# A change to a kernel

A Trainium2 kernel in raw Bass. Each change is traced through the code before it is run; then its result is given, and at the end why.

## The inputs

From the reference program:

~~~python
kernel_name = 'mk_recurrent_d2_jaxref_r8_3e0e69'
~~~

The reference program's inputs, by name, type and shape:

~~~text
L0_attn_x: float32 [8, 512, 128]
L0_attn_Wq: float32 [128, 128]
L0_attn_bq: float32 [128]
L0_attn_Wk: float32 [128, 128]
L0_attn_bk: float32 [128]
L0_attn_Wv: float32 [128, 128]
L0_attn_bv: float32 [128]
L0_attn_Wo: float32 [128, 128]
L0_attn_bo: float32 [128]
L0_ffn_ln_w: float32 [128]
L0_ffn_ln_b: float32 [128]
L0_ffn_router_w: float32 [128, 8]
L0_ffn_gate_w: float32 [8, 128, 256]
L0_ffn_up_w: float32 [8, 128, 256]
L0_ffn_down_w: float32 [8, 256, 128]
L0_ffn_sh_gate: float32 [128, 256]
L0_ffn_sh_up: float32 [128, 256]
L0_ffn_sh_down: float32 [256, 128]
L1_attn_W_in: float32 [128, 256]
L1_attn_conv_w: float32 [256, 1, 4]
L1_attn_conv_b: float32 [256]
L1_attn_W_x: float32 [256, 40]
L1_attn_W_dt: float32 [8, 256]
L1_attn_b_dt: float32 [256]
L1_attn_A_log: float32 [256, 16]
L1_attn_D: float32 [256]
L1_attn_W_out: float32 [256, 128]
L1_ffn_w_gate: int32 [384, 128]
L1_ffn_w_up: int32 [384, 128]
L1_ffn_w_down: int32 [128, 384]
~~~

## The kernel

This version passes the check below. Parts that the changes do not touch are left out, as marked.

~~~python
import concourse.bass as bass
from concourse import mybir
from contextlib import ExitStack
def attention_moe_mamba_ffn(nc, t, out):
    fp32 = mybir.dt.float32
    i32 = mybir.dt.int32
    u32 = mybir.dt.uint32
    ALU = mybir.AluOpType
    ACT = mybir.ActivationFunctionType
    X = mybir.AxisListType.X
    ds = bass.ds
    P = 128
    NB, L, D = t["x"].shape
    TPB = L // P
    NT = NB * TPB
# ... lines 16 to 21 left out
    KH = DI // P
# ... lines 23 to 31 left out
    with ctx:
        def sb(name, shape, dt=fp32):
            return ctx.enter_context(nc.sbuf_tensor(name, shape, dt))
        def sem(name):
            return ctx.enter_context(nc.semaphore(name))
# ... lines 37 to 50 left out
        psum = ctx.enter_context(nc.psum_tensor("psum", [P, 8, 512], fp32))
# ... lines 52 to 90 left out
        s_passed = sem("waits_passed")
        def alone(eng):
            eng.sem_inc(s_passed, 1)
        s_w = sem("weights_loaded")
        s_we = sem("attention_and_expert_weights_loaded")
        s_lw = sem("layer1_weights_loaded")
        s_x = [sem(f"x_loaded_{i}") for i in range(NB)]
        s_amin = sem("p4_A_bounded")
        s_aexp = sem("p4_A_exp")
# ... lines 100 to 113 left out
        with ExitStack() as ph:
# ... lines 115 to 130 left out
            first = sb1("first", [P, NT])
# ... lines 132 to 142 left out
            S = {n: sem("p1_" + n) for n in
                 ("xn", "z", "xT_ps", "zT_ps", "xnT", "nfT", "vo_ps", "vo", "logit_ps", "top", "half", "score",
                  "nf_ps", "xs")}
            s_dve = sem("p1_dve_step")
            s_var = sem("p1_variance_ready")
            s_std = sem("p1_std_ready")
            s_eps = sem("p1_eps_set")
            s_rs = sem("p1_rstd_ready")
            s_zero = sem("p1_zeros_ready")
            s_zd = sem("p1_slots_zeroed")
            s_ids = sem("p1_row_numbers_ready")
            s_ones = sem("p1_bv_ones")
            s_bvb = sem("p1_bv_broadcast")
            s_wvo = sem("p1_wvo_ps")
            s_wvo_sb = sem("p1_wvo_sb")
            s_vob = sem("p1_vo_bias_ready")
            s_oh = sem("p2_onehot_ready")
            s_cnt = sem("p2_counts_ps")
# ... lines 161 to 168 left out
            def _(sp):
                for b in range(NB):
                    sp.dma_start(x_all[:, b * TPB:(b + 1) * TPB, :],
                                 t["x"][b].rearrange("(j p) d -> p j d", p=P)).then_inc(s_x[b], 16)
                sp.wait_ge(s_w, 16 * 12)
                for dst, src in [(WqT[:, :], t["WqT"]), (WkT[:, :], t["WkT"]),
# ... lines 175 to 180 left out
                    sp.dma_start(dst, src).then_inc(s_we, 16)
                sp.wait_ge(s_ids, 1)
                z4 = xs_dram.rearrange("(a p r) d -> a p (r d)", a=4, p=P)
                for a in range(4):
                    sp.dma_start(z4[a], zeros[:, :, :].rearrange("p r e -> p (r e)")).then_inc(s_zd, 16)
                sp.wait_ge(s_zd, 64)
# ... lines 187 to 253 left out
            def _(act):
# ... lines 255 to 265 left out
                def turned_z(b):
                    act.wait_ge(S["zT_ps"], b + 1)
                    nc.scalar.activation(nfT_all[:, b * L:(b + 1) * L], bank[bZ[b % 2]], ACT.Identity,
                                         bias=cols[:, 3:4], scale=cols[:, 2:3]).then_inc(S["nfT"], 1)
# ... lines 270 to 282 left out
                nc.scalar.activation(std[:, 0, :], sumsq[:, :], ACT.Sqrt, bias=eps[:, 0:1], scale=1.0 / D)\
# ... lines 284 to 287 left out
                nc.scalar.activation(std[:, 1, :], tmp[:, :], ACT.Sqrt, bias=eps[:, 0:1], scale=1.0 / D)\
# ... lines 289 to 300 left out
            def _(dve):
# ... lines 302 to 384 left out
                link(nc.vector.tensor_reduce(first[:, :], eq[:, :, :], X, ALU.min))
                link(nc.vector.tensor_tensor(onehot[:, :, :], first[:, None, :].to_broadcast([P, NE, NT]),
# ... lines 387 to 416 left out
        with ExitStack() as ph:
# ... lines 418 to 437 left out
            S = {n: sem("p3_" + n) for n in names}
            s_sc = sem("p3_scattered")
            s_cr = sem("p3_credits_given")
            def at(b, n, c):
                return (b + 1) * names[n] + c
# ... lines 443 to 452 left out
            E = {n: sem("p4_" + n) for n in ("xT_ps", "xT", "gu_ps", "th", "ha", "hm", "hT_ps", "hT", "y_ps", "y")}
            s_in = [sem(f"p4_slots_loaded_{i}") for i in range(XN)]
            s_out = [sem(f"p4_rows_sent_{i}") for i in range(UN)]
# ... lines 456 to 461 left out
            def _(sp):
                kh = "(h p) a -> p h a"
                with nc.allow_non_contiguous_dma("columns of small vectors"):
                    for dst, src in [(W_in[:, :], t["W_in"]),
# ... lines 466 to 472 left out
                        sp.dma_start(dst, src).then_inc(s_lw, 16)
                sp.wait_ge(S["k_ps"], at(NB - 1, "k_ps", 1))
                sp.wait_ge(s_sc, NT * 16)
                for u in range(XN):
                    sp.dma_start(xs_t[:, u, :], slots(xs_dram, u)).then_inc(s_in[u], 16)
                sp.wait_ge(S["shg_ps"], at(NB - 1, "shg_ps", KI))
                sp.dma_start(taps_b, t["conv_w"].rearrange("c k -> (c k)").rearrange("(a n) -> a n", a=1)
                             .to_broadcast([P, TAPS * DI])).then_inc(s_lw, 16)
                for dst, src in [(wi[:, 0:HID], t["wg"]), (wi[:, HID:2 * HID], t["wu"]),
                                 (wi[:, 2 * HID:3 * HID].rearrange("p (k d) -> p k d", d=D),
                                  t["wd"].rearrange("(k p) d -> p k d", p=P))]:
                    sp.dma_start(dst, src).then_inc(s_lw, 16)
                for u in range(SLOT_TILES - XN):
                    sp.wait_ge(E["xT_ps"], u + 1)
                    sp.wait_ge(s_out[u % UN], 16 * (u // UN + 1))
                    sp.dma_start(xs_t[:, u % XN, :], slots(xs_dram, u + XN)).then_inc(s_in[u % XN], 16)
# ... lines 489 to 505 left out
            def _(pe):
# ... lines 507 to 529 left out
                    def w(n, c):
                        pe.wait_ge(S[n], at(b, n, c))
# ... lines 532 to 593 left out
                def up(u):
# ... lines 595 to 599 left out
                    alone(pe)
                    nc.tensor.matmul(bank[2 + u % 2], xT[:, u % 2, :], gud_flat[:, ds(expert[u], 2 * I)],
                                     start=True, stop=True).then_inc(E["gu_ps"], 1)
                def turn_h(u):
# ... lines 604 to 606 left out
                    elif u == 1:
# ... lines 608 to 614 left out
                def dn(u):
# ... lines 616 to 618 left out
                    elif u == 1:
                        pe.wait_ge(S["res"], at(NB - 1, "res", 1))
                    alone(pe)
# ... lines 622 to 644 left out
            def _(act):
                def keys(b):
                    act.wait_ge(S["k_ps"], at(b, "k_ps", 1))
                    act.wait_ge(S["s_ps"], at(b, "s_ps", 0))
                    nc.scalar.activation(k_w[:, :], bank[6], ACT.Identity, bias=cols[:, 1:2]).then_inc(S["k_sb"], 1)
# ... lines 650 to 659 left out
                def round_(b, more):
                    def w(n, c):
                        act.wait_ge(S[n], at(b, n, c))
                    def probs(j):
# ... lines 664 to 667 left out
                        nc.scalar.activation(PR[:, j % 2, :], W[:, j % 2, :], ACT.Exp, bias=nbias[:, j:j + 1],
# ... lines 669 to 729 left out
            def _(dve):
# ... lines 731 to 744 left out
                def round_(b, first, more):
                    def w(n, c):
                        dve.wait_ge(S[n], at(b, n, c))
# ... lines 748 to 779 left out
                    if not first:
                        inverse(b - 1)
                    shared(0)
                    if not first:
# ... lines 784 to 816 left out
                def layer1_weights(k):
# ... lines 818 to 821 left out
                    elif k < 5:
# ... lines 823 to 826 left out
                    elif k < 7:
                        h = k - 5
                        nc.vector.tensor_scalar(W_outD[:, h, :], W_out[:, h, :], Dcol[:, h:h + 1], None, ALU.mult)
                    elif k < 10:
                        m = slice((k - 7) * 2 * P, (k - 6) * 2 * P)
                        nc.vector.tensor_scalar(wgu[:, m], wi[:, m], DEQUANT, None, ALU.mult)
                    elif k == 10:
                        nc.vector.tensor_scalar(wd[:, :, :].rearrange("p k d -> p (k d)"), wi[:, 2 * HID:3 * HID],
                                                0.5 * DEQUANT, None, ALU.mult)
                    elif k == 11:
# ... lines 837 to 844 left out
        with ExitStack() as ph:
# ... lines 846 to 849 left out
            RA = 2
            ON_ACT = (5, 7, 9, 15)
            ON_DVE = tuple(n for n in range(NS) if n not in ON_ACT)
            Bbc = attn_all[:, :, :].rearrange("p j d -> p (j d)").rearrange("p (n l) -> p n l", l=L)
            Bbc2 = nf_all[:, :, :].rearrange("p j d -> p (j d)").rearrange("p (n l) -> p n l", l=L)
            def B_pair(q):
                half = Bbc2 if q < NP // 2 else Bbc
                m = (2 * q) % (NS // 2)
                return half[:, m:m + 2, :]
            hring = xnT_all[:, :].rearrange("p (r n l) -> p r n l", n=2, l=L)
            dbx = nfT_all[:, :].rearrange("p (r n l) -> p r n l", n=2, l=L)
            dA = psum[:, 0:2 * RA, :].rearrange("p (r n) l -> p r n l", n=2)
            tc_ = sb6("tconv", [P, KH, L])
            xv = sb6("xv", [P, KH, L])
            tf = sb6("tf", [P, L])
            fa = sb6("fa", [P, L])
            hff = sb6("hff", [P, KF, L])
            ssmT = sb6("ssmT", [P, L])
            Cc = sb6("Cc", [P, 2, TPB, NS])
            tg = sb6("tg", [P, L])
            G1 = sb6("G1", [P, 2, L])
            ab = sb6("ab", [P, KH, L])
            rl = sb6("rl", [P, KH, L])
            lg = sb6("lg", [P, KH, L])
            e1 = sb6("e1", [P, KH, L])
            delta = sb6("delta", [P, 2, KH, L])
            du = sb6("du", [P, 2, KH, L])
            acc = sb6("acc", [P, 2, TPB, D])
            skip_sb = sb6("skip_sb", [P, 2, TPB, D])
            ts = sb6("ts", [P, len(ON_ACT), TPB, D])
            accP = sb6("accP", [P, TPB, D])
            ow = sb6("ow", [P, TPB, D])
            GROUPS = ((0,), (1, 2), (3, 4, 5, 6, 7))
            mean1 = sb6("mean1", [P, NT])
            var1 = sb6("var1", [P, NT])
            tmp1 = sb6("tmp1", [P, NT])
            std1 = sb6("std1", [P, NT])
            rs1 = sb6("rs1", [P, NT])
            eps1 = sb6("eps1", [P, 1])
            over = xnT_all[:, :]
            g_w = over[:, 4 * L:6 * L].rearrange("p (r l) -> p r l", l=L)
            sg = over[:, 6 * L:8 * L].rearrange("p (r l) -> p r l", l=L)
            xn1 = ts
            F = {n: sem("p5_" + n) for n in ("col", "si", "sg", "x1", "bn", "mv", "var", "std", "rs", "xn", "xT_ps", "xT")}
            s_moe = [sem(f"p5_gathered_{i}") for i in range(2)]
            s_set = sem("p6_zeros_set")
# ... lines 896 to 901 stand in the diff
                     "ts": len(ON_ACT), "accP": len(ON_ACT),
                     "dA": 2 * NP, "dbx": 2 * NP, "scan": 2 * NP, "G": NS, "acc": len(ON_DVE) * TPB, "os": 1, "og": 1, "ow": 1}
            S = {n: sem("p6_" + n) for n in names}
            def at(b, n, c):
                return (b + 2) * names[n] + c
            bM, Gb = (4, 5), (6, 7)
            def drained(eng, b, n):
                if n < 0:
                    b, n = b - 1, n + NS
                if n in ON_ACT:
                    eng.wait_ge(S["ts"], at(b, "ts", ON_ACT.index(n) + 1))
                else:
                    eng.wait_ge(S["acc"], at(b, "acc", (ON_DVE.index(n) + 1) * TPB))
            def rounds(eng, round_):
                round_(-1, 1, scan=False, prep=True, ahead=True, end=False)
                round_(0, 0, scan=True, prep=True, ahead=True, end=False)
                with eng.Fori(0, (NB - 4) // 2) as r:
                    round_(r * 2 + 1, 1, scan=True, prep=True, ahead=True, end=True)
                    round_(r * 2 + 2, 0, scan=True, prep=True, ahead=True, end=True)
                round_(NB - 3, 1, scan=True, prep=True, ahead=True, end=True)
                round_(NB - 2, 0, scan=True, prep=True, ahead=False, end=True)
                round_(NB - 1, 1, scan=True, prep=False, ahead=False, end=True)
                round_(NB, 0, scan=False, prep=False, ahead=False, end=True)
            block = ph.enter_context(nc.Block())
            @block.sync
            def _(sp):
                def round_(b, p, scan, prep, ahead, end):
                    if prep:
                        sp.wait_ge(S["ssm"], at(b + 1, "ssm", 1))
                        alone(sp)
                        sp.dma_start(bt_dram[ds(b + 1, 1)].rearrange("a n l -> (a n) l"), ssmT[RDT:RDT + NS, :])\
                            .then_inc(s_bst, 16)
                    if end:
                        sp.wait_ge(S["ow"], at(b - 1, "ow", 1))
                        alone(sp)
                        sp.dma_start(out[ds(b - 1, 1)].rearrange("a (j p) d -> p (a j) d", p=P), ow[:, :, :])\
                            .then_inc(s_o, 16)
                    if prep:
                        sp.wait_ge(s_bst, (b + 3) * 16)
                        alone(sp)
                        for q in range(NP):
                            if not scan and q == NP // 2:
                                sp.wait_ge(F["sg"], NB)
                            sp.wait_ge(S["dbx"], at(b, "dbx", 2 * q + 2))
                            alone(sp)
                            sp.dma_start(B_pair(q), bt_dram[ds(b + 1, 1), 2 * q:2 * q + 2, :].to_broadcast([P, 2, L]))\
                                .then_inc(s_bld[q], 16)
                rounds(sp, round_)
                sp.wait_ge(s_o, 16 * (NB + 1))
            @block.gpsimd
            def _(pool):
                for n, per in names.items():
                    pool.sem_inc(S[n], 2 * per)
                pool.sem_inc(s_bst, 16)
                pool.sem_inc(s_o, 16)
                for b in range(NB):
                    if b >= 2:
                        pool.wait_ge(s_moe[b % 2], 16 * (b // 2))
                    pool.dma_start(res_all[:, b * TPB:(b + 1) * TPB, :],
                                   moe_dram[b * L:(b + 1) * L, :].rearrange("(j p) d -> p j d", p=P),
                                   accum_op=ALU.add).then_inc(s_moe[b % 2], 16)
                def round_(b, p, scan, prep, ahead, end):
                    def w(n, c):
                        pool.wait_ge(S[n], at(b + 1, n, c))
                    def sum_scaled(c, i):
                        pool.wait_ge(S["ts"], at(c, "ts", i + 1))
                        pool.wait_ge(S["accP"], at(c, "accP", i if i > 1 else 0))
                        if i == 1:
                            pool.wait_ge(S["og"], at(c - 1, "og", 1))
                        nc.gpsimd.tensor_tensor(accP[:, :, :], ts[:, 0, :, :] if i == 1 else accP[:, :, :],
                                                ts[:, i, :, :], ALU.add).then_inc(S["accP"], 2 if i == 1 else 1)
                    def output():
                        pool.wait_ge(S["acc"], at(b - 1, "acc", len(ON_DVE) * TPB))
                        pool.wait_ge(S["accP"], at(b - 1, "accP", len(ON_ACT)))
                        pool.wait_ge(s_o, b * 16)
                        nc.gpsimd.tensor_tensor(ow[:, :, :], acc[:, 1 - p, :, :], accP[:, :, :], ALU.add)\
                            .then_inc(S["os"], 1)
                        pool.wait_ge(S["os"], at(b - 1, "os", 1))
                        pool.wait_ge(S["G1"], at(b - 1, "G1", 1))
                        nc.gpsimd.tensor_tensor(ow[:, :, :], ow[:, :, :],
                                                G1[:, 1 - p, :].rearrange("p (j d) -> p j d", d=D),
                                                ALU.mult).then_inc(S["og"], 1)
                        pool.wait_ge(S["og"], at(b - 1, "og", 1))
                        nc.gpsimd.tensor_tensor(ow[:, :, :], ow[:, :, :], x_all[:, ds((b - 1) * TPB, TPB), :], ALU.add)\
                            .then_inc(S["ow"], 1)
# ... lines 987 to 1008 stand in the diff
                            .then_inc(S["du"], 1)
                    if scan:
                        pool.wait_ge(S["du"], at(b, "du", 1))
                        for q in range(NP):
                            if q == 1 and end:
                                sum_scaled(b - 1, 2)
# ... lines 1015 to 1027 stand in the diff
                                i = 2 * q + h
                                pool.wait_ge(S["scan"], at(b, "scan", i + 1 - R))
                                nc.gpsimd.tensor_tensor(dbx[:, i % R, :, :], B_pair(q),
                                                        du[:, p, h:h + 1, :].to_broadcast([P, 2, L]), ALU.mult)\
                                    .then_inc(S["dbx"], 1)
                        if prep:
                            drives()
                    elif end:
                        sum_scaled(b - 1, 2)
                        sum_scaled(b - 1, 3)
                        output()
                rounds(pool, round_)
            @block.tensor
            def _(pe):
                def mm(o, l, r, start=True, stop=True):
                    return nc.tensor.matmul(o, l, r, start=start, stop=stop)
                def x_in(c, h):
                    if h == 0:
                        pe.wait_ge(S["hf"], at(c - 1, "hf", 0))
                    else:
                        pe.wait_ge(S["G1"], at(c - 1, "G1", 0))
                    for d in range(TAPS):
                        ins = mm(bank[bM[h]][:, d:L], W_taps[:, TAPS - 1 - d, h * P:(h + 1) * P],
                                 xn1T_all[:, ds(c * L, L - d)], d == 0, d == TAPS - 1)
                    ins.then_inc(S["xv_ps"], 1)
                def round_(b, p, scan, prep, ahead, end):
                    bS, bC, bD = (bM[1], bM[1], bM) if scan else (0, 1, (2, 3))
                    def w(n, c):
                        pe.wait_ge(S[n], at(b + 1, n, c))
                    def project(n):
                        if not scan:
                            return
                        q = n // 2
                        pe.wait_ge(S["scan"], at(b, "scan", 2 * q + 2))
                        drained(pe, b, n - 2)
                        for j in range(TPB):
                            for h in range(KH):
                                ins = mm(bank[Gb[n % 2]][:, j * P:(j + 1) * P],
                                         hring[:, (2 * q + h) % R, n % 2, j * P:(j + 1) * P], W_out[:, h, :],
                                         h == 0, h == KH - 1)
                        ins.then_inc(S["G"], 1)
                    def ffn_up(k):
                        if prep:
                            w("rl", KH)
                        else:
                            pe.wait_ge(S["G1"], at(b, "G1", 0))
                        pe.wait_ge(S["hf"], at(b, "hf", k))
                        mm(bank[bM[0]], wgu[:, k * P:(k + 1) * P], xn1T_all[:, ds(b * L, L)])
                        mm(bank[bM[1]], wgu[:, HID + k * P:HID + (k + 1) * P], xn1T_all[:, ds(b * L, L)])\
                            .then_inc(S["ff_ps"], 1)
                    def ssm():
                        w("xv", KH)
                        for h in range(KH):
                            ins = mm(bank[bM[0]][0:RX, :], W_x[:, h, :], xv[:, h, :], h == 0, h == KH - 1)
                        ins.then_inc(S["ssm_ps"], 1)
                    def C_rows():
                        w("ssm", 1)
                        if scan:
                            w("acc0", 1)
                        for j in range(TPB):
                            ins = nc.tensor.transpose(bank[bC][:, j * P:(j + 1) * P],
                                                      ssmT[:, j * P:(j + 1) * P], ident)
                        ins.then_inc(S["C_ps"], 1)
                    def dt(h):
                        w("ssm", 1)
                        if h and scan:
                            w("C", 1)
                        mm(bank[bD[h]], W_dt[:, h * P:(h + 1) * P], ssmT[:, :]).then_inc(S["dt_ps"], 1)
                    def skip():
                        for j in range(TPB):
                            for h in range(KH):
                                ins = mm(bank[bS][:, j * P:(j + 1) * P], xv[:, h, j * P:(j + 1) * P],
                                         W_outD[:, h, :], h == 0, h == KH - 1)
                        ins.then_inc(S["acc_ps"], 1)
                    def ffn_down():
                        pe.wait_ge(S["hf"], at(b, "hf", KF))
                        for j in range(TPB):
                            for k in range(KF):
                                ins = mm(bank[bM[1]][:, j * P:(j + 1) * P], hff[:, k, j * P:(j + 1) * P], wd[:, k, :],
                                         k == 0, k == KF - 1)
                        ins.then_inc(S["dn_ps"], 1)
                    def first_preparation():
                        ssm()
                        dt(0)
                        dt(1)
                        turn(1)
                        turn(2)
                        skip()
# ... lines 1116 to 1124 stand in the diff
                    if scan and prep and not end:
                        pe.wait_ge(F["xT"], NB)
                    if prep and not scan:
                        first_preparation()
                        return
                    for q in range(NP):
                        if q:
                            project(2 * q - 2)
                            project(2 * q - 1)
                        if prep:
                            if q == 0:
                                ssm()
                                skip()
                            elif q == 1:
                                C_rows()
                                dt(0)
                                dt(1)
                        if scan:
                            if 2 <= q < 5:
                                ffn_up(q - 2)
                            elif q == 5:
                                ffn_down()
                        if q >= 6 and ahead:
                            x_in(b + 2, q - 6)
                    project(NS - 2)
                    project(NS - 1)
                def turn(i):
                    pe.wait_ge(F["xn"], i + 1)
                    if i >= 2:
                        pe.wait_ge(F["xT"], i - 1)
                    for j in range(TPB):
                        ins = nc.tensor.transpose(bank[Gb[i % 2]][:, j * P:(j + 1) * P], xn1[:, i % 4, j, :], ident)
                    ins.then_inc(F["xT_ps"], 1)
                pe.wait_ge(s_set, 1)
                turn(0)
                pe.wait_ge(F["xT"], 1)
                x_in(0, 0)
                x_in(0, 1)
                rounds(pe, round_)
# ... lines 1164 to 1172 stand in the diff
                        for k in range(2):
                            ins = nc.scalar.activation(dA[:, i % RA, k, 1:L], delta[:, p, h, 1:L], ACT.Exp,
                                                       scale=A[:, h, 2 * q + k:2 * q + k + 1])
                        ins.then_inc(S["dA"], 1)
                def gates(i):
                    act.wait_ge(s_moe[i % 2], 16 * (i // 2 + 1))
                    if i >= 2:
                        act.wait_ge(F["sg"], i - 1)
                    nc.scalar.activation(g_w[:, i % 2, :], res_all[:, i * TPB:(i + 1) * TPB, :]
                                         .rearrange("p j d -> p (j d)"), ACT.Silu).then_inc(F["si"], 1)
                def roots(g):
                    act.wait_ge(F["var"], g + 1)
                    c = slice(GROUPS[g][0] * TPB, (GROUPS[g][-1] + 1) * TPB)
                    nc.scalar.activation(std1[:, c], var1[:, c], ACT.Sqrt, bias=eps1[:, 0:1], scale=1.0 / D).then_inc(F["std"], 1)
                def turned(i):
                    act.wait_ge(F["xT_ps"], i + 1)
                    nc.scalar.activation(xn1T_all[:, i * L:(i + 1) * L], bank[Gb[i % 2]], ACT.Copy).then_inc(F["xT"], 1)
                def conv_silu(c, h):
                    act.wait_ge(S["xv_ps"], at(c, "xv_ps", h + 1))
                    act.wait_ge(S["xv"], at(c, "xv", h + 1 - KH))
                    nc.scalar.activation(tc_[:, h, :], bank[bM[h]], ACT.Tanh, bias=convb[:, h:h + 1])\
                        .then_inc(S["tc"], 1)
                    act.wait_ge(S["tc"], at(c, "tc", h + 1))
                    nc.scalar.activation(bank[bM[h]], bank[bM[h]], ACT.Identity, bias=convb[:, h:h + 1])\
                        .then_inc(S["yh"], 1)
                def scale_state(c, p, i):
                    n = ON_ACT[i]
                    act.wait_ge(S["G"], at(c, "G", n + 1))
                    act.wait_ge(S["C"], at(c, "C", 1))
                    act.wait_ge(S["accP"], at(c, "accP", max(i, 1) + 1 - len(ON_ACT)))
                    for j in range(TPB):
                        ins = nc.scalar.activation(ts[:, i, j, :], bank[Gb[n % 2]][:, j * P:(j + 1) * P], ACT.Copy,
                                                   scale=Cc[:, p, j, n:n + 1])
                    ins.then_inc(S["ts"], 1)
                def round_(b, p, scan, prep, ahead, end):
                    bS, bC, bD = (bM[1], bM[1], bM) if scan else (0, 1, (2, 3))
                    def w(n, c):
                        act.wait_ge(S[n], at(b + 1, n, c))
                    def ffn_tanh(k):
                        act.wait_ge(S["ff_ps"], at(b, "ff_ps", k + 1))
                        act.wait_ge(S["fa"], at(b, "fa", k))
                        nc.scalar.activation(tf[:, :], bank[bM[0]], ACT.Tanh, scale=0.5).then_inc(S["tf"], 1)
                    def ssm_out():
                        w("ssm_ps", 1)
                        w("dt_ps", 0)
                        act.wait_ge(s_bst, (b + 2) * 16)
                        nc.scalar.activation(ssmT[0:RX, :], bank[bM[0]][0:RX, :], ACT.Copy).then_inc(S["ssm"], 1)
                    def C_out():
                        w("C_ps", 1)
                        drained(act, b - 1, NS - 1)
                        drained(act, b - 1, NS - 2)
                        nc.scalar.activation(Cc[:, 1 - p, :, :],
# ... lines 1225 to 1235 stand in the diff
                    def exp_neg():
                        w("rl", KH)
# ... lines 1238 to 1248 stand in the diff
                        nc.scalar.activation(e1[:, :, :], e1[:, :, :], ACT.Identity, bias=1.0, scale=-1.0)\
                            .then_inc(S["e1"], 1)
                    def skip_out():
                        w("acc_ps", 1)
                        act.wait_ge(S["acc"], at(b - 1, "acc", TPB))
                        nc.scalar.activation(skip_sb[:, 1 - p, :, :], bank[bS].rearrange("p (j d) -> p j d", d=D),
                                             ACT.Copy)\
                            .then_inc(S["acc0"], 1)
                    def gate_tanh():
                        act.wait_ge(S["dn_ps"], at(b, "dn_ps", 1))
                        act.wait_ge(S["G1"], at(b, "G1", 0))
                        nc.scalar.activation(tg[:, :], bank[bM[1]], ACT.Tanh).then_inc(S["tg"], 1)
                    def first_preparation():
                        ssm_out()
                        abs_relu(0)
                        abs_relu(1)
                        exp_neg()
# ... lines 1266 to 1281 stand in the diff
                    if prep and not scan:
                        first_preparation()
                        return
                    for q in range(NP):
                        if scan and q + 1 < NP:
                            decays(b, p, q + 1)
                        if q == 0 and end:
                            scale_state(b - 1, 1 - p, 3)
                        if scan and 3 <= q < 6:
                            scale_state(b, p, q - 3)
                        if scan and 2 <= q < 5:
                            ffn_tanh(q - 2)
                        if scan and q == 5:
                            gate_tanh()
                        if not prep:
                            continue
                        if q == 0:
                            ssm_out()
                            skip_out()
                        elif q == 1:
                            C_out()
                            abs_relu(0)
                            abs_relu(1)
                            exp_neg()
                        elif q == 2:
                            ln_one_plus()
                        elif q == 3:
                            one_plus()
                            one_minus()
                        elif q == 6 and ahead:
                            conv_silu(b + 2, 0)
                        elif q == 7:
                            decays(b + 1, 1 - p, 0)
                            if ahead:
                                conv_silu(b + 2, 1)
                gates(0)
                roots(0)
                gates(1)
                turned(0)
                gates(2)
                gates(3)
                gates(4)
                conv_silu(0, 0)
                gates(5)
                conv_silu(0, 1)
# ... lines 1327 to 1331 left out
            def _(dve):
# ... lines 1333 to 1378 left out
                def round_(b, p, scan, prep, ahead, end):
                    def w(n, c):
                        dve.wait_ge(S[n], at(b + 1, n, c))
                    def ws(n, c):
                        dve.wait_ge(S[n], at(b, n, c))
                    def scans(q):
                        if not scan:
                            return
                        for h in range(KH):
                            i = 2 * q + h
                            ws("dA", i + 1)
                            ws("dbx", i + 1)
                            ws("G", 2 * (q + 1 - 2))
                            nc.vector.tensor_tensor_scan(hring[:, i % R, :, :].rearrange("p n l -> p (n l)"),
                                                         dA[:, i % RA, :, :].rearrange("p n l -> p (n l)"),
                                                         dbx[:, i % R, :, :].rearrange("p n l -> p (n l)"),
                                                         0.0, ALU.mult, ALU.add).then_inc(S["scan"], 1)
# ... lines 1396 to 1409 left out
                    def conv_gate(h):
                        if h == 0:
                            w("acc_ps", 0)
                            w("du", 0)
                        w("yh", h + 1)
                        nc.vector.scalar_tensor_tensor(xv[:, h, :], tc_[:, h, :], 1.0, bank[bM[h]],
                                                       ALU.add, ALU.mult).then_inc(S["xv"], 1)
                    def first_columns():
                        w("C", 1)
                        w("acc0", 1)
                        w("rl", KH)
                        nc.vector.memset(dA[:, :, :, 0:1], 0.0).then_inc(F["col"], 1)
                    def softplus_high():
                        w("lg", 1)
                        w("rl", KH)
                        nc.vector.tensor_tensor(lg[:, :, :], lg[:, :, :], rl[:, :, :], ALU.add).then_inc(S["sp"], 1)
                    def softplus_low():
                        w("e1", 1)
                        nc.vector.tensor_tensor(e1[:, :, :], ab[:, :, :], e1[:, :, :], ALU.add).then_inc(S["corr"], 1)
                    def deltas():
                        w("sp", 1)
                        w("corr", 1)
                        nc.vector.tensor_tensor(delta[:, 1 - p, :, :], e1[:, :, :], lg[:, :, :], ALU.add)\
                            .then_inc(S["delta"], 1)
                    def drives():
                        w("delta", 1)
                        nc.vector.tensor_tensor(du[:, 1 - p, :, :], delta[:, 1 - p, :, :], xv[:, :, :], ALU.mult)\
                            .then_inc(S["du"], 1)
                    def ffn_hidden(k):
                        ws("tf", k + 1)
                        ws("hf", k)
                        nc.vector.scalar_tensor_tensor(fa[:, :], tf[:, :], 1.0, bank[bM[0]], ALU.add, ALU.mult)\
                            .then_inc(S["fa"], 1)
                        ws("fa", k + 1)
                        ws("dn_ps", 0)
                        nc.vector.scalar_tensor_tensor(hff[:, k, :], fa[:, :], 0.5, bank[bM[1]], ALU.mult, ALU.mult)\
                            .then_inc(S["hf"], 1)
                    def gate():
                        ws("tg", 1)
                        dve.wait_ge(S["og"], at(b - 1, "og", 0))
                        nc.vector.scalar_tensor_tensor(G1[:, p, :], tg[:, :], 1.0, bank[bM[1]], ALU.add, ALU.mult)\
                            .then_inc(S["G1"], 1)
                    def first_preparation():
                        conv_gate(0)
                        residual(4)
                        conv_gate(1)
                        residual(5)
                        norms(1)
# ... lines 1458 to 1466 stand in the diff
                    if prep and not scan:
                        first_preparation()
                        return
                    for q in range(NP):
                        scans(q)
                        if scan and 3 <= q < 6:
                            ffn_hidden(q - 3)
                        if q == 0:
                            if prep:
                                conv_gate(0)
                                conv_gate(1)
                            if end:
                                for m in (NS - 2, NS - 1):
                                    if m in ON_DVE:
                                        add_state(b - 1, 1 - p, m)
                        elif scan:
                            for m in (2 * q - 2, 2 * q - 1):
                                if m in ON_DVE:
                                    add_state(b, p, m)
                        if scan and q == 6:
                            gate()
                residual(0)
                moments(0)
                norms(0)
                residual(1)
                residual(2)
                moments(1)
                residual(3)
                rounds(dve, round_)
_RENAME = {"x": "L0_attn_x", "Wv": "L0_attn_Wv", "bq": "L0_attn_bq", "bk": "L0_attn_bk", "bv": "L0_attn_bv",
           "bo": "L0_attn_bo", "ln_w": "L0_ffn_ln_w", "ln_b": "L0_ffn_ln_b", "router": "L0_ffn_router_w",
           "gate": "L0_ffn_gate_w", "up": "L0_ffn_up_w", "down": "L0_ffn_down_w", "sh_gate": "L0_ffn_sh_gate",
           "sh_up": "L0_ffn_sh_up", "sh_down": "L0_ffn_sh_down", "W_in": "L1_attn_W_in", "conv_b": "L1_attn_conv_b",
           "W_x": "L1_attn_W_x", "W_dt": "L1_attn_W_dt", "b_dt": "L1_attn_b_dt", "A_log": "L1_attn_A_log",
           "D": "L1_attn_D", "W_out": "L1_attn_W_out"}
_TRANSPOSED = {"WqT": "L0_attn_Wq", "WkT": "L0_attn_Wk", "WoT": "L0_attn_Wo", "wg": "L1_ffn_w_gate",
               "wu": "L1_ffn_w_up", "wd": "L1_ffn_w_down"}
def _shape_constants(tiles, experts):
    import numpy as np
    p = np.arange(128)
    over = np.ones((128, 1), np.float32)
    parts = [np.eye(128), (p[:, None] < p[None, :]), np.ones((128, 128)), over * (128 * np.arange(tiles)),
             over * np.arange(tiles + experts), over * (np.arange(experts) - experts)]
    return np.ascontiguousarray(np.concatenate([a.astype(np.float32) for a in parts], axis=1))
# ... lines 1511 to 1527 left out
~~~

## The check

Each version is built for the chip and then run in the instruction-level simulator with its race detector on. The run must end, and the outputs must be finite and agree with the reference within bounds. A version can fail by a data race, a semaphore race, a deadlock, NaN or inf, wrong values, a read of memory that it has not written, or a refusal by the build. The simulator fills memory that was never written with NaN and refuses most reads of bytes that still belong to an earlier tile.

## Change 1, to the kernel above

~~~diff
--- before.py
+++ after.py
@@ -896,6 +896,7 @@
             s_bst = sem("p6_B_stored")
             s_bld = [sem(f"p6_B_loaded_{q}") for q in range(NP)]
             s_o = sem("p6_out_stored")
+            s_sp = sem("p6_softplus_summed")
             names = {"xv_ps": KH, "yh": KH, "tc": KH, "xv": KH, "ff_ps": KF, "tf": KF, "fa": KF, "hf": KF,
                      "ssm_ps": 1, "ssm": 1, "C_ps": 1, "C": 1, "dn_ps": 1, "tg": 1, "G1": 1, "dt_ps": KH, "rl": KH,
                      "ey": 1, "lg": 1, "e1": 1, "corr": 1, "sp": 1, "delta": 1, "du": 1, "acc_ps": 1, "acc0": 1, "t": 1,
@@ -987,22 +988,19 @@
                     def softplus_high():
                         w("lg", 1)
                         w("rl", KH)
-                        w("delta", 0)
                         alone(pool)
-                        nc.gpsimd.tensor_tensor(lg[:, :, :], lg[:, :, :], rl[:, :, :], ALU.add).then_inc(S["sp"], 1)
+                        pool.dma_start(delta[:, 1 - p, :, :], rl[:, :, :], accum_op=ALU.add).then_inc(s_sp, 16)
                     def softplus_low():
                         w("e1", 1)
-                        nc.gpsimd.tensor_tensor(e1[:, :, :], ab[:, :, :], e1[:, :, :], ALU.add)\
-                            .then_inc(S["corr"], 1)
+                        alone(pool)
+                        pool.dma_start(e1[:, :, :], ab[:, :, :], accum_op=ALU.add).then_inc(s_sp, 16)
                     def deltas():
-                        w("sp", 1)
-                        w("corr", 1)
-                        pool.wait_ge(S["dA"], at(b, "dA", 0))
-                        pool.wait_ge(S["du"], at(b, "du", 0))
-                        nc.gpsimd.tensor_tensor(delta[:, 1 - p, :, :], e1[:, :, :], lg[:, :, :], ALU.add)\
-                            .then_inc(S["delta"], 1)
+                        pool.wait_ge(s_sp, b * 48 + 32)
+                        alone(pool)
+                        pool.dma_start(delta[:, 1 - p, :, :], e1[:, :, :], accum_op=ALU.add).then_inc(s_sp, 16)
                     def drives():
-                        w("delta", 1)
+                        pool.wait_ge(s_sp, (b + 1) * 48)
+                        alone(pool)
                         w("xv", KH)
                         pool.wait_ge(S["dbx"], at(b, "dbx", 0))
                         nc.gpsimd.tensor_tensor(du[:, 1 - p, :, :], delta[:, 1 - p, :, :], xv[:, :, :], ALU.mult)\
@@ -1015,13 +1013,13 @@
                             if q == 3 and end:
                                 sum_scaled(b - 1, 3)
                                 output()
+                            if q == 4 and prep:
+                                softplus_high()
                             if q == 5 and prep:
-                                softplus_high()
+                                softplus_low()
                             if q == 6 and prep:
-                                softplus_low()
+                                deltas()
                             if q == 7:
-                                if prep:
-                                    deltas()
                                 sum_scaled(b, 1)
                             pool.wait_ge(s_bld[q], (b + 1) * 16)
                             for h in range(KH):
@@ -1116,9 +1114,9 @@
                         C_rows()
                         pe.wait_ge(F["xT"], 2)
                         x_in(b + 2, 0)
-                        x_in(b + 2, 1)
                         turn(3)
                         turn(4)
+                        x_in(b + 2, 1)
                         turn(5)
                         turn(6)
                         turn(7)
@@ -1164,9 +1162,11 @@
             @block.scalar
             def _(act):
                 nc.scalar.activation(std1[:, 0:1], b_dt[:, 0:1], ACT.Silu)
-                def decays(b, p, q):
-                    if q == 0:
+                def decays(b, p, q, first=False):
+                    if q == 0 and first:
                         act.wait_ge(S["delta"], at(b, "delta", 1))
+                    elif q == 0:
+                        act.wait_ge(s_sp, b * 48)
                     for h in range(KH):
                         i = 2 * q + h
                         act.wait_ge(S["scan"], at(b, "scan", i + 1 - RA))
@@ -1225,11 +1225,16 @@
                                              bank[bC].rearrange("p (j n) -> p j n", n=P)
                                              [:, :, RDT + NS:RX], ACT.Copy)\
                             .then_inc(S["C"], 1)
+                    def taken():
+                        if end:
+                            act.wait_ge(s_sp, b * 48)
+                        elif scan:
+                            act.wait_ge(S["delta"], at(0, "delta", 1))
                     def abs_relu(h):
                         w("dt_ps", h + 1)
                         w("corr", 0)
                         w("lg", 0)
-                        w("delta", 0)
+                        taken()
                         nc.scalar.activation(ab[:, h, :], bank[bD[h]], ACT.Abs, bias=b_dt[:, h:h + 1])
                         nc.scalar.activation(rl[:, h, :], bank[bD[h]], ACT.Relu, bias=b_dt[:, h:h + 1])\
                             .then_inc(S["rl"], 1)
@@ -1238,11 +1243,11 @@
                         nc.scalar.activation(ab[:, :, :], ab[:, :, :], ACT.Exp, scale=-1.0).then_inc(S["ey"], 1)
                     def ln_one_plus():
                         w("ey", 1)
-                        w("delta", 0)
-                        nc.scalar.activation(lg[:, :, :], ab[:, :, :], ACT.Ln, bias=1.0).then_inc(S["lg"], 1)
+                        taken()
+                        nc.scalar.activation(delta[:, 1 - p, :, :] if scan else lg[:, :, :], ab[:, :, :], ACT.Ln, bias=1.0).then_inc(S["lg"], 1)
                     def one_plus():
                         w("ey", 1)
-                        w("delta", 0)
+                        taken()
                         nc.scalar.activation(e1[:, :, :], ab[:, :, :], ACT.Identity, bias=1.0).then_inc(S["t"], 1)
                     def one_minus():
                         w("t", 1)
@@ -1266,16 +1271,16 @@
                         ln_one_plus()
                         one_plus()
                         one_minus()
+                        skip_out()
+                        C_out()
                         turned(1)
                         turned(2)
-                        skip_out()
-                        C_out()
                         roots(2)
-                        decays(b + 1, 1 - p, 0)
+                        decays(b + 1, 1 - p, 0, True)
                         conv_silu(b + 2, 0)
-                        conv_silu(b + 2, 1)
                         turned(3)
                         turned(4)
+                        conv_silu(b + 2, 1)
                         turned(5)
                         turned(6)
                         turned(7)
@@ -1458,9 +1463,9 @@
                         residual(6)
                         residual(7)
                         moments(2)
-                        first_columns()
                         softplus_high()
                         softplus_low()
+                        first_columns()
                         deltas()
                         drives()
                         norms(2)
~~~

### Trace

1. The diff, in order.
 - Names: adds `s_sp`, outside `names`, so it starts at 0.
 - Pool `softplus_high`: the add into `lg` with `S["sp"]` becomes an accumulating DMA of `rl` into `delta[:, 1 - p]`, `s_sp` +16.
 - Pool `softplus_low`: the add with `S["corr"]` becomes an accumulating DMA of `ab` into `e1`, `s_sp` +16.
 - Pool `deltas`: an accumulating DMA of `e1` into `delta`, +16; `S["delta"]` and the waits on `dA` and `du` go. `drives` waits `s_sp`.
 - Pool schedule: the three move to q = 4, 5, 6.
 - PE first preparation: `x_in(b + 2, 1)` moves behind `turn(4)`.
 - ACT: `decays` waits `s_sp`, or `S["delta"]` when `first`; `taken()` replaces `w("delta", 0)`; `Ln` writes `delta[:, 1 - p]` when `scan`.
 - ACT first preparation: `skip_out` and `C_out` go before `turned(1)`; `conv_silu(b + 2, 1)` goes later.
 - DVE first preparation: `first_columns` goes after `softplus_low`.

2. New operands. Is the accumulating DMA legal? `delta[:, 1 - p, :, :]`, `rl`, `ab`, `e1` are all `[P, KH, L]` in SBUF, made by `sb6` as is `lg`, and the queue is Pool. The Trainium skill ties accumulation during DMA to the GpSimd path, and that is the one used. Neither dtype nor shape differs between source and destination. Closed.

3. `s_sp` arithmetic in round 0 (p = 0, first round in which Pool runs these). High and low each add 16; `deltas` waits 0*48 + 32 = 32. Can a partial count of one plus the other meet it? The skill warns of that when two DMAs share one semaphore, but only 32 increments have been issued by then and all 32 are demanded, so both have landed. `deltas` brings 48; `drives` waits (0 + 1)*48 = 48. `decays(1, 1, 0)` waits 1*48. Closed for round 0.

4. Data in round 0. `Ln` writes `delta[:, 1]`, then increments `lg`; Pool `softplus_high` waits `w("lg", 1)` and `w("rl", KH)` before its DMA. `e1` is written by `one_plus` and `one_minus`; `softplus_low` waits `w("e1", 1)`. `ab` was finished by `Exp`, since `one_plus` waits `w("ey", 1)` and `one_minus` waits `w("t", 1)`. `delta[:, 1]` has no earlier reader: the preparation of round -1 has p = 1 and writes `delta[:, 0]`. `taken()` with scan and not end waits `S["delta"]` at (0 + 2)*1 + 1 = 3, which is 2 initial plus the DVE `deltas` of round -1. Closed for this round.

5. First preparation, round -1. ACT now runs `skip_out` and `C_out` before `turned(1)`. Does PE reach `skip` and `C_rows` without `turned(1)`? PE does `turn(1)`, then `turn(2)`, which waits `F["xT"]` at 1, met by `turned(0)`; then `skip` and `C_rows`. Only afterwards does it wait `F["xT"]` at 2, after which `turned(1)` has run. `turn(3)` needs `xT` 2 and `turn(4)` needs 3, given by `turned(1)` and `turned(2)`. `x_in(1, 1)` follows `turn(4)` and `conv_silu(1, 1)` follows `turned(4)`, so the two queues agree. No cycle there among printed lines.

6. `first_columns` moved. Does the memset of `dA` still precede the ACT writes of `dA`? It stands on DVE before `deltas`, and `decays(0, 0, 0, True)` waits `S["delta"]` at 3, incremented by that later DVE instruction. The skill states that VectorE is a strict FIFO. Its waits `C` and `acc0` keep it behind the reads of banks 0 and 1, and `rl` behind those of banks 2 and 3. ACT gives these before any wait on `delta`. Closed.

7. Removed increments: who still waits on them? Pool no longer increments `S["sp"]`, `S["corr"]` or `S["delta"]`. Each begins at `pool.sem_inc(S[n], 2 * per)` = 2. DVE `softplus_high`, `softplus_low` and `deltas` are called only in DVE's `first_preparation`, once, in round -1, so each ends at 3. For `delta`, ACT's `w("delta", 0)` waits were replaced by `taken()`, and `decays` uses it only for `first`; all printed ones need 3. For `sp`, the remaining wait is in DVE `deltas` of round -1, at (0 + 2) + 1 = 3, met.

8. `corr` has another waiter. `abs_relu` keeps, as an unchanged diff line, `w("corr", 0)`, with `w` on ACT being `act.wait_ge(S[n], at(b + 1, n, c))` and `at(b, n, c)` = `(b + 2) * names[n] + c`.
 - Round -1: at(0, "corr", 0) = 2; the initial 2 meets it.
 - Round 0: at(1, "corr", 0) = 3; DVE's increment of round -1 meets it.
 - Round 1 (first trip of `Fori`, prep=True): at(2, "corr", 0) = 4; the count is 3.
Formerly the Pool `softplus_low` of round 0 gave the fourth. Could another increment supply it? The `softplus_low` now has `.then_inc(s_sp, 16)` only, and the printed DVE loop after `first_preparation` calls none of the three. Omitted lines lie in DVE's setup and the `add_state` region; the printed schedule shows no `softplus_low` elsewhere. Is the loop entered? `GROUPS` ends at 7, which fits NB = 8, so `(NB - 4) // 2` = 2 trips; even with none, round NB - 3 also has prep=True and needs more than 3. ACT stops at q = 1 of round 1 in `abs_relu(0)`.

9. What hangs with it. ACT never issues `rl`, `lg` or further `decays` in round 1. Pool then waits at q = 4 on `w("lg", 1)`, DVE waits `dA`, PE waits `scan`. Nothing on those engines can raise `corr`. The stop is certain on every schedule.

10. Later hazards. `Ln` into `delta[:, 1 - p]` in the steady rounds and its ordering against Pool `drives` of an earlier round would matter only from round 1, and lies behind the stopped `abs_relu`. The DMA writes of round 0 are ordered by steps 3 and 4. None of these comes first.

11. Weighing: no race or refusal shows before round 1 in the printed lines. The certain fault is the orphaned `w("corr", 0)`, asking for 4 from a semaphore that stays at 3. The forecast is a deadlock in round 1 of the last phase.

Verdict before the run: it deadlocks (chance of passing: 3 in 100).

### Result

The version deadlocked.

~~~text
DeadlockException: Deadlock detected!
simulate(): machine quiescent with 5 timeline(s) still parked — deadlock:
  The program has branches, so an instruction said to be still to come may never run.
  Core 0: ACT is stuck at I-7038 (EventSemaphore, just before kernel.py:1238): p6_corr (Sem236) is 3 and must be >= 4. Everything found on this core that adds to it has run; DVE I-7870 (TensorTensor, kernel.py:1433) is the last in program order.
  Core 0: PL is stuck at I-9616 (FusedRegOps, just before kernel.py:992): p6_lg (Sem234) is 4 and must be >= 5. ACT I-7075 (Activation, kernel.py:1247) would add 1, but comes 21 instructions after I-7038, where ACT is stuck; 3 more instructions would add to it.
  Core 0: PE is stuck at I-5612 (RegisterAlu, just before kernel.py:1041): p6_rl (Sem232) is 8 and must be >= 10. ACT I-7045 (Activation, kernel.py:1239) would add 1, but comes 3 instructions after I-7038, where ACT is stuck; 7 more instructions would add to it.
  Core 0: SP is stuck at I-4367 (EventSemaphore, just before kernel.py:948): p6_dbx (Sem246) is 56 and must be >= 58. PL I-4700 (TensorTensor, kernel.py:1028) adds 1 on each pass of its loop, and PL is stuck in that loop at I-9616; 79 more instructions would add to it.
  Core 0: DVE is stuck at I-8249 (EventSemaphore, just before kernel.py:1397): p6_dA (Sem245) is 54 and must be >= 55. ACT I-6978 (Activation, kernel.py:1174) adds 1 on each pass of its loop, and ACT is stuck in that loop at I-7038; 77 more instructions would add to it.
~~~

## Trying a fix

Step 8 found this fault: ACT waits in `abs_relu` for `p6_corr` to reach 4, and it stays at 3 after the DVE add. Delete that wait; `taken()` already covers the DMA reads of `ab` and `rl`, and in round 0 the DVE reads through `S["delta"]`.

~~~diff
--- before.py
+++ after.py
@@ -1233,5 +1233,4 @@
                     def abs_relu(h):
                         w("dt_ps", h + 1)
-                        w("corr", 0)
                         w("lg", 0)
                         taken()
~~~

In round b `taken()` asks `s_sp` for b*48, so all three DMAs of each earlier steady round have landed; round 0 asks for the DVE delta, itself behind `sp` and `corr`. No removed increment has a waiter left. The next Pool DMAs follow the wait in `drives`, so uncounted increments are ordered. The risk is a hidden race on `delta[:, 1 - p]` from round 1, but the `du` and `scan` waits appear to order its old readers. Chance of passing: 87 in 100.

The patched version passed the check.

The run confirms that nothing else waits on `corr` beyond its count, and that no later race or wrong value shows in this check; the patched version was not run on a chip. The patch cures the fault: the orphaned wait goes and `taken()` keeps the real order. It gives up no part of the change. No other printed wait on `sp`, `corr` or `delta` asks for an increment that the change took away.

## Why change 1 failed

A wait for at least a count can be met only by increments that the program still makes, so when a producer moves to another semaphore and no other increment takes its place, each wait on the old one that counted on it has to be moved, lowered or, where other waits keep its order, dropped. That follows from the `wait_ge` calls and `then_inc` calls in the code. Before the change, Pool's `softplus_low` added one to `corr` in each steady round, and that kept `w("corr", 0)` satisfied.

A chip would hang too: the Trainium skill lists unsatisfiable semaphore waits as a cause of hangs. That is not run.

The trace in hindsight. The forecast was right, and for the right cause, the one in step 8. Step 9 has one false detail, "PE waits `scan`": PE waits on `rl`, in `ffn_up(0)` at q = 2. The scans it needed by then, up to `2 * q + 2` = 4 of that round, had run, since DVE stopped only at the seventh `dA`. The Pool stop at q = 4 on `lg` and the DVE stop on `dA` are confirmed. Step 8 set aside left-out DVE lines; the message settles that none of them adds to `corr` later. Step 10 left the later `delta` ordering open; the patched version, which drops only the wait, passed the check, so no race shows there in the simulator. The printed lines agree: Pool waits `du` for the old drive before it issues the DMAs that `taken()` counts.

To carry over. When a producer is moved to a new semaphore, list every wait on the old one, on every engine, and compute its threshold for each round against the initial count and the increments that remain, including waits on unchanged lines between edited ones.
